# Attention key layout and energy matmuls regrouped per burst, with buffer counts trimmed to make room

A Trainium2 kernel in Tile, reviewed for correctness before it was run.

## The reference

~~~python
import numpy as np
import jax
import jax.numpy as jnp
def _softmax(x, axis=-1):
    return jax.nn.softmax(x, axis=axis)
def _gelu(x):
    return jax.nn.gelu(x, approximate=True)
def _silu(x):
    return jax.nn.silu(x)
def _sigmoid(x):
    return jax.nn.sigmoid(x)
def _layernorm(x, axis=-1, eps=1e-5):
    m = jnp.mean(x, axis=axis, keepdims=True)
    v = jnp.var(x, axis=axis, keepdims=True)
    return (x - m) / jnp.sqrt(v + eps)
def _scatter_add(tgt, idx, src, axis=0):
    return tgt.at[idx].add(src)
def _segment_sum(src, seg, n):
    return jax.ops.segment_sum(src, seg, n)
kernel_name = 'mk_conv_preact_d2_conv_nchw64_e1c7c7'
def setup_inputs(seed: int = 0):
    np.random.seed(seed)
    _w = jnp.asarray
    def _rec_inputs():
        import jax
        import jax.numpy as jnp
        _gk = jax.random.key(seed)
        x = -0.0006537 + 1.001 * jax.random.normal(jax.random.fold_in(_gk, 1), (4, 64, 96, 96), jnp.float32)
        return x
    x = _rec_inputs()
    def _L0_conv_setup():
        import jax, jax.numpy as jnp
        import numpy as np
        key = jax.random.key(seed)
        ks = jax.random.split(key, 10)
        B, C, H, W = (4, 64, 96, 96)
        C8 = C // 8
        R = C // 16
        s = 0.05
        return {'x': jax.random.normal(ks[0], (B, C, H, W), dtype=jnp.float32), 'wq': jax.random.normal(ks[1], (C8, C), dtype=jnp.float32) * s, 'bq': jnp.zeros((C8,), dtype=jnp.float32), 'wk': jax.random.normal(ks[2], (C8, C), dtype=jnp.float32) * s, 'bk': jnp.zeros((C8,), dtype=jnp.float32), 'wv': jax.random.normal(ks[3], (C, C), dtype=jnp.float32) * s, 'bv': jnp.zeros((C,), dtype=jnp.float32), 'ca_w1': jax.random.normal(ks[4], (R, C), dtype=jnp.float32) * s, 'ca_w2': jax.random.normal(ks[5], (C, R), dtype=jnp.float32) * s}
    _L0_conv_all = _L0_conv_setup()
    _L0_conv_in = {k: v for k, v in _L0_conv_all.items() if k in ('wq', 'bq', 'wk', 'bk', 'wv', 'bv', 'ca_w1', 'ca_w2', )}
    del _L0_conv_all
    def _L1_conv_setup():
        import jax, jax.numpy as jnp
        import numpy as np
        key = jax.random.key(seed)
        ks = jax.random.split(key, 5)
        B, C_in, C_out, H, W, k = (16, 64, 64, 256, 256, 16)
        scale = 1.0 / (C_in * C_out)
        return {'u': jax.random.normal(ks[0], (B, C_in, H, W), dtype=jnp.float32), 'W_pos_re': scale * jax.random.normal(ks[1], (C_in, C_out, k, k), dtype=jnp.float32), 'W_pos_im': scale * jax.random.normal(ks[2], (C_in, C_out, k, k), dtype=jnp.float32), 'W_neg_re': scale * jax.random.normal(ks[3], (C_in, C_out, k, k), dtype=jnp.float32), 'W_neg_im': scale * jax.random.normal(ks[4], (C_in, C_out, k, k), dtype=jnp.float32)}
    _L1_conv_all = _L1_conv_setup()
    _L1_conv_in = {k: v for k, v in _L1_conv_all.items() if k in ('W_pos_re', 'W_pos_im', 'W_neg_re', 'W_neg_im', )}
    del _L1_conv_all
    return {
        "x": x,
        "L0_conv_wq": _L0_conv_in["wq"],
        "L0_conv_bq": _L0_conv_in["bq"],
        "L0_conv_wk": _L0_conv_in["wk"],
        "L0_conv_bk": _L0_conv_in["bk"],
        "L0_conv_wv": _L0_conv_in["wv"],
        "L0_conv_bv": _L0_conv_in["bv"],
        "L0_conv_ca_w1": _L0_conv_in["ca_w1"],
        "L0_conv_ca_w2": _L0_conv_in["ca_w2"],
        "L1_conv_W_pos_re": _L1_conv_in["W_pos_re"],
        "L1_conv_W_pos_im": _L1_conv_in["W_pos_im"],
        "L1_conv_W_neg_re": _L1_conv_in["W_neg_re"],
        "L1_conv_W_neg_im": _L1_conv_in["W_neg_im"],
    }
def reference(x, L0_conv_wq, L0_conv_bq, L0_conv_wk, L0_conv_bk, L0_conv_wv, L0_conv_bv, L0_conv_ca_w1, L0_conv_ca_w2, L1_conv_W_pos_re, L1_conv_W_pos_im, L1_conv_W_neg_re, L1_conv_W_neg_im):
    import jax
    import jax.numpy as jnp
    def _L0_conv_ref(x, wq, bq, wk, bk, wv, bv, ca_w1, ca_w2):
        import jax, jax.numpy as jnp
        import numpy as np
        B, C, H, W = x.shape
        N = H * W
        q = jnp.einsum('bchw,oc->bohw', x, wq) + bq[None, :, None, None]
        k = jnp.einsum('bchw,oc->bohw', x, wk) + bk[None, :, None, None]
        v = jnp.einsum('bchw,oc->bohw', x, wv) + bv[None, :, None, None]
        Q = q.reshape(B, -1, N)
        K = k.reshape(B, -1, N)
        V = v.reshape(B, C, N)
        energy = jnp.einsum('bcn,bcm->bnm', Q, K)
        att = jax.nn.sigmoid(energy)
        out = jnp.einsum('bcm,bnm->bcn', V, att).reshape(B, C, H, W)
        out = out + x
        avg = out.mean(axis=(2, 3))
        mx = out.max(axis=(2, 3))
        def mlp(f):
            h = jax.nn.relu(jnp.einsum('bc,rc->br', f, ca_w1))
            return jnp.einsum('br,cr->bc', h, ca_w2)
        scale = jax.nn.sigmoid(mlp(avg) + mlp(mx))
        return out * scale[:, :, None, None]
    def _L1_conv_ref(u, W_pos_re, W_pos_im, W_neg_re, W_neg_im):
        import jax, jax.numpy as jnp
        import numpy as np
        B, C_in, H, W = u.shape
        C_out = W_pos_re.shape[1]
        k = W_pos_re.shape[2]
        W_half = W // 2 + 1
        k_h = min(k, H // 2)
        k_w = min(k, W_half)
        R_pos = (W_pos_re + 1j * W_pos_im)[:, :, :k_h, :k_w]
        R_neg = (W_neg_re + 1j * W_neg_im)[:, :, :k_h, :k_w]
        u_hat = jnp.fft.rfft2(u, norm='ortho')
        top = jnp.einsum('bchw,cohw->bohw', u_hat[:, :, :k_h, :k_w], R_pos)
        bot = jnp.einsum('bchw,cohw->bohw', u_hat[:, :, H - k_h:, :k_w], R_neg)
        v_hat = jnp.zeros((B, C_out, H, W_half), dtype=u_hat.dtype)
        v_hat = v_hat.at[:, :, :k_h, :k_w].set(top)
        v_hat = v_hat.at[:, :, H - k_h:, :k_w].set(bot)
        return jnp.fft.irfft2(v_hat, s=(H, W), norm='ortho')
    def _gn(v, G=32, eps=1e-5):
        B_, C_, H_, W_ = v.shape
        g = v.reshape(B_, G, C_ // G, H_, W_)
        m = jnp.mean(g, axis=(2, 3, 4), keepdims=True)
        s = jnp.var(g, axis=(2, 3, 4), keepdims=True)
        return ((g - m) / jnp.sqrt(s + eps)).reshape(v.shape)
    def _ln_c(v, eps=1e-6):
        m = jnp.mean(v, axis=1, keepdims=True)
        s = jnp.var(v, axis=1, keepdims=True)
        return (v - m) / jnp.sqrt(s + eps)
    def _ln_t(v, eps=1e-5):
        m = jnp.mean(v, axis=-1, keepdims=True)
        s = jnp.var(v, axis=-1, keepdims=True)
        return (v - m) / jnp.sqrt(s + eps)
    def _to_tokens(v):
        B_, C_, H_, W_ = v.shape
        return v.reshape(B_, C_, H_ * W_).transpose(0, 2, 1)
    def _from_tokens(t, like):
        B_, C_, H_, W_ = like.shape
        return t.transpose(0, 2, 1).reshape(B_, C_, H_, W_)
    x = x + _L0_conv_ref(_gn(x), L0_conv_wq, L0_conv_bq, L0_conv_wk, L0_conv_bk, L0_conv_wv, L0_conv_bv, L0_conv_ca_w1, L0_conv_ca_w2)
    x = x + _L1_conv_ref(_gn(x), L1_conv_W_pos_re, L1_conv_W_pos_im, L1_conv_W_neg_re, L1_conv_W_neg_im)
    return x
~~~

## The kernel before

This version passed the check below.

~~~python
from contextlib import ExitStack
import concourse.bass as bass
import concourse.tile as tile
from concourse import mybir
from concourse._compat import with_exitstack
F32 = mybir.dt.float32
F32R = mybir.dt.float32r
AF = mybir.ActivationFunctionType
ALU = mybir.AluOpType
AX = mybir.AxisListType
PSUM = bass.MemoryType.PSUM
P = 128
B, C, H, W = 4, 64, 96, 96
N = H * W
NPAIR = B // 2
C8 = C // 8
R = C // 16
KW = 16
KH = 32
NB = 512
NBLK = N // NB
NCH = N // P
BURST = 6
PART = 3
BURSTS = 2 * NCH // BURST
U = KH * KW * 6
UPAD = 26
STRIP = 8 * W
NSTRIP = N // STRIP
GN_EPS = 1e-5
FIRST = {"wq": P, "wk": P, "wv": P, "pav": P, "bq": 1, "bk": 1, "low": 2, "nhalf": 1, "bv": P}
SECOND = {"w1": 2 * R, "w2": P, "ident": P, "fw": 2 * KW, "fh": 4 * KH, "gh": H, "gw": 4 * W}
PLACE, _at = {}, 0
for _name, _n in {**FIRST, **SECOND}.items():
    PLACE[_name] = slice(_at, _at + _n)
    _at += _n
NCONST = _at
NFIRST = sum(FIRST.values())
@with_exitstack
def tile_kernel(ctx: ExitStack, tc: tile.TileContext, x, cst, spec, out):
    nc = tc.nc
    xf = x.rearrange("b c h w -> (b c) (h w)")
    outf = out.rearrange("b c h w -> (b c) (h w)")
    const = ctx.enter_context(tc.tile_pool(name="const", bufs=1))
    xpool = ctx.enter_context(tc.tile_pool(name="xpool", bufs=1))
    small = ctx.enter_context(tc.tile_pool(name="small", bufs=2))
    work = ctx.enter_context(tc.tile_pool(name="work", bufs=1))
    dram = ctx.enter_context(tc.tile_pool(name="dram", bufs=1, space=bass.MemoryType.DRAM))
    cs = const.tile([P, NCONST], F32, tag="cs", name="cs")
    nc.scalar.dma_start(cs[:, :NFIRST], cst[:, :NFIRST])
    xs = []
    for p in range(NPAIR):
        xt = xpool.tile([P, N], F32, tag=f"x{p}", name=f"x{p}")
        for s in range(9):
            cols = bass.ts(s, N // 9)
            queue = nc.scalar if p == 0 and s % 3 == 1 else nc.sync
            queue.dma_start(xt[:, cols], xf[bass.ts(p, P), cols])
        xs.append(xt)
    nc.scalar.dma_start(cs[:, NFIRST:], cst[:, NFIRST:])
    def named(name, rows=P):
        return cs[:rows, PLACE[name]]
    pav, nhalf, low_sb, ident = named("pav"), named("nhalf"), named("low"), named("ident")
    turn = [0]
    def evacuate(dst, src):
        turn[0] ^= 1
        if turn[0]:
            nc.vector.tensor_copy(dst, src)
        else:
            nc.scalar.copy(dst, src)
    def group_stats(stats, bank, name):
        mv = small.tile([P, 2], F32, tag="mv", name=f"mv_{name}")
        mr = small.tile([P, 2], F32, tag=f"mr_{name}", name=f"mr_{name}")
        t = small.tile([P, 1], F32, tag="t", name=f"t_{name}")
        def first():
            nc.vector.bn_aggr(mv, stats.rearrange("p s k -> p (s k)"))
        def second():
            pm = bank(f"pm_{name}")
            nc.tensor.matmul(pm[:, 0:1], pav, mv[:, 0:1], start=True, stop=True)
            nc.vector.tensor_copy(mr[:, 0:1], pm[:, 0:1])
            d = small.tile([P, 1], F32, tag="d", name=f"d_{name}")
            nc.vector.tensor_tensor(d, mv[:, 0:1], mr[:, 0:1], ALU.subtract)
            nc.vector.scalar_tensor_tensor(t, d, d, mv[:, 1:2], ALU.mult, ALU.add)
        def third():
            pv = bank(f"pv_{name}")
            nc.tensor.matmul(pv[:, 0:1], pav, t, start=True, stop=True)
            ve = small.tile([P, 1], F32, tag="ve", name=f"ve_{name}")
            nc.vector.tensor_scalar(ve, pv[:, 0:1], GN_EPS, None, ALU.add)
            nc.gpsimd.tensor_tensor(mr[:, 1:2], ve, nhalf, ALU.pow)
        return mr, [first, second, third]
    def normalize(dst, src, mr):
        nc.vector.tensor_scalar(dst, src, mr[:, 0:1], mr[:, 1:2], ALU.subtract, ALU.mult)
    class Layer1:
        def __init__(self, p, gate, bank, move, queues):
            self.p, self.gate, self.bank, self.move = p, gate, bank, move
            self.queues = queues
            self.stats = small.tile([P, 2 * NSTRIP, 6], F32, tag="stats1", name=f"stats1_{p}")
            self.xts = {}
            self.ad = dram.tile([H, 2 * KW, P], F32, tag=f"ad{p}", name=f"ad_{p}")
            self.ah = None
            self.vt = None
            self.vd = dram.tile([6, KH, KW * C], F32, tag=f"vd{p}", name=f"vd_{p}")
            self.outs = {}
        def result(self, s, old, load=True):
            p, cols = self.p, bass.ts(s, STRIP)
            if load:
                nc.sync.dma_start(old, xf[bass.ts(p, P), cols])
            nc.vector.scalar_tensor_tensor(xs[p][:, cols], xs[p][:, cols], self.gate, old,
                                           ALU.mult, ALU.add)
            for i in (2 * s, 2 * s + 1):
                nc.vector.bn_stats(self.stats[:, i, :], xs[p][:, bass.ts(i, STRIP // 2)])
        def stats_steps(self):
            p = self.p
            mr, steps = group_stats(self.stats, self.bank, f"l1_{p}")
            self.rs = small.tile([P, 3, 2], F32, tag="rs", name=f"rs_{p}")
            def spread():
                pr = self.bank(f"pr_{p}")
                for b in range(2):
                    for part in range(2):
                        nc.tensor.matmul(pr[bass.ts(part, C), bass.ts(b, 2)],
                                         ident[:, bass.ts(b, C)], mr, start=True, stop=True)
                v = pr[:, :4].rearrange("q (b t) -> q t b", t=2)
                m = small.tile([P, 2], F32, tag="m", name=f"m_{p}")
                nc.vector.tensor_scalar(m, v[:, 0, :], float(-H), None, ALU.mult)
                nc.vector.tensor_copy(self.rs[:, 0, :], v[:, 1, :])
                nc.vector.tensor_scalar(self.rs[:, 1, :], v[:, 1, :], -1.0, None, ALU.mult)
                nc.vector.tensor_tensor(self.rs[:, 2, :], m, self.rs[:, 0, :], ALU.mult)
            return steps + [spread]
        def transposes(self, r):
            pt = self.bank(f"pt_{self.p}_{r}")
            for i in range(4):
                nc.tensor.transpose(pt[:W, bass.ts(i, P)], xs[self.p][:, bass.ts(4 * r + i, W)],
                                    ident)
            self.xts[r] = work.tile([W, NB], F32, tag="xT", bufs=5, name=f"xT_{self.p}_{r}")
            self.move(self.xts[r], pt[:W, :])
        def along_w(self, m):
            pa = self.bank(f"pa_{self.p}_{m}")
            for g in range(4):
                nc.tensor.matmul(pa[bass.ts(g, 2 * KW), :], named("fw", W), self.xts[4 * m + g],
                                 start=True, stop=True)
            ae = work.tile([P, NB], F32, tag="ae", bufs=2, name=f"ae_{self.p}_{m}")
            self.move(ae, pa)
            if self.ah is None:
                self.ah = work.tile([P, 2 * KW * P], F32, tag="ah", name=f"ah_{self.p}")
            for g in range(4):
                self.queues[0].dma_start(
                    self.ad[16 * m + 4 * g:16 * m + 4 * g + 4].rearrange("i k c -> k i c"),
                    ae[bass.ts(g, 2 * KW), :].rearrange("k (i c) -> k i c", c=P))
            rows = bass.ts(m, 16)
            self.queues[0].dma_start(self.ah[rows, :], self.ad[rows].rearrange("h k c -> h (k c)"))
        def along_h(self, i):
            b, half = i // 2, i % 2
            ah = self.ah.rearrange("h (s k b c) -> h s k b c", k=KW, b=2, c=C)
            u = self.ut[:, :U].rearrange("q (h k s b) -> q h k s b", k=KW, s=3, b=2)
            if i == 0:
                nc.vector.memset(self.ut[:, U:], 0.0)
            pu = self.bank(f"pu_{self.p}_{i}")
            fh = named("fh", H)
            for k in range(KW // 2):
                for s in range(2):
                    for part in range(2):
                        first = KH * (2 - s - part)
                        nc.tensor.matmul(pu[bass.ts(part, C), bass.ts(k, 2 * KH)],
                                         ah[:H, s, half * (KW // 2) + k, b, :],
                                         fh[:, first:first + 2 * KH],
                                         start=(s == 0), stop=(s == 1))
            v = pu.rearrange("q (k s h) -> q k s h", s=2, h=KH)
            ks = bass.ts(half, KW // 2)
            nc.vector.tensor_scalar(u[:, :, ks, 1:3, b].rearrange("q h k s -> q k s h"), v,
                                    self.rs[:, 0, b:b + 1], None, ALU.mult)
            nc.vector.tensor_scalar(u[:, :, ks, 0, b].rearrange("q h k -> q k h"),
                                    v[:, :, 1, :], self.rs[:, 1, b:b + 1], None, ALU.mult)
        def constant_mode(self):
            for rows, slot, op in ((slice(0, C), 1, ALU.add), (slice(C, P), 2, ALU.add),
                                   (slice(C, P), 0, ALU.subtract)):
                at = self.ut[rows, 2 * slot:2 * slot + 2]
                nc.vector.tensor_tensor(at, at, self.rs[rows, 2, :], op)
        def weights(self, q):
            for g in range(4):
                nc.sync.dma_start(self.wts[4 * q + g], spec[4 * q + g])
        def mix(self, q, half):
            if self.vt is None:
                self.vt = work.tile([P, 2, KW, C], F32, tag="ah", name=f"vt_{self.p}")
            pv = self.bank(f"pv_{self.p}_{q}_{half}")
            for k in range(KW // 2):
                kw = half * (KW // 2) + k
                for g in range(4):
                    at = ((4 * q + g) * KW + kw) * 6
                    nc.tensor.matmul(pv[bass.ts(g, 32), bass.ts(k, C)], self.ut[:, at:at + 32],
                                     self.wts[4 * q + g][:, bass.ts(kw, C)],
                                     start=True, stop=True)
            vm = self.vms[q]
            self.move(vm[:, bass.ts(half, NB)], pv)
            if half == 0:
                return
            for g in range(4):
                self.queues[g % 2].dma_start(self.vd[:, 4 * q + g, :], vm[32 * g:32 * g + 6, :])
            if q % 4 == 3:
                rows = slice(4 * q - 12, 4 * q + 4)
                vd = self.vd.rearrange("(s b) h m -> b h s m", b=2)
                for b in range(2):
                    for part in range(2):
                        to = 64 * b + 32 * part
                        self.queues[part].dma_start(
                            self.vt[to + rows.start:to + rows.stop, :, :, :].rearrange(
                                "h e k o -> h e (k o)"),
                            vd[b, rows, 1 - part:3 - part, :])
        def back_h(self, which):
            HQ = H // 4
            pz = [self.bank(f"pz_{self.p}_{b}_{m}") for b, m in which]
            for i in range(16):
                for j in range(4):
                    for n, (b, m) in enumerate(which):
                        rows = bass.ts(b, 2 * KH)
                        nc.tensor.matmul(
                            pz[n][bass.ts(j, 2 * KW), bass.ts(i, HQ)],
                            self.vt[rows, :, :, 16 * m + i].rearrange("q e k -> q (e k)"),
                            cs[rows, PLACE["gh"]][:, bass.ts(j, HQ)], start=True, stop=True)
            for n, (b, m) in enumerate(which):
                at = C * b + 16 * m
                self.move(self.z[:, :, at:at + 16].rearrange("q h m -> q m h"),
                          pz[n][:, :16 * HQ].rearrange("q (m h) -> q m h", h=HQ))
        def back_w(self, i, x1d):
            s = i // 2
            cols = bass.ts(s, STRIP)
            if i % 2 == 0:
                self.old = work.tile([P, STRIP], F32, tag="old", bufs=2, name=f"x1_{self.p}_{s}")
                nc.sync.dma_start(self.old, x1d[:, cols])
            py = self.bank(f"py_{self.p}_{i}")
            nc.tensor.matmul(py[:, :4 * W], self.z[:, i, :], named("gw"), start=True, stop=True)
            o = self.old[:, bass.ts(i % 2, 4 * W)]
            nc.vector.tensor_tensor(o, py[:, :4 * W], o, ALU.add)
            if i % 2:
                nc.sync.dma_start(outf[bass.ts(self.p, P), cols], self.old)
    with tc.tile_pool(name="kv", bufs=1) as kvp, \
            tc.tile_pool(name="q", bufs=2) as qp, \
            tc.tile_pool(name="att", bufs=2) as attp, \
            tc.tile_pool(name="ps_s", bufs=1, space=PSUM) as ps_s, \
            tc.tile_pool(name="ps_a", bufs=2, space=PSUM) as ps_a:
        eb = [ps_s.tile([P, PART, NB], F32, tag=f"e{i}", name=f"e{i}") for i in range(2)]
        kT = kvp.tile([P, NCH // 2, P], F32R, tag="kT", name="kT")
        vT = kvp.tile([P, NCH, P], F32, tag="vT", name="vT")
        def bank_a(name):
            return ps_a.tile([P, NB], F32, tag="a", name=name)
        def halves(src, bias, name):
            u = qp.tile([P, NB], F32, tag="full", name=f"full_{name}", bufs=1)
            h = qp.tile([P, NB], F32R, tag="high", name=f"high_{name}")
            nc.vector.tensor_scalar(u, src, bias, None, ALU.add)
            nc.vector.tensor_copy(h, u)
            return u, h
        mark = [None]
        def low_or_high(dst, u, h, is_low):
            mark[0] = nc.vector.scalar_tensor_tensor(dst, h.bitcast(F32), is_low, u,
                                                     ALU.mult, ALU.add)
        def later(step):
            with tc.issue_after(mark[0].ins):
                step()
        def keys(p, s):
            pp = bank_a(f"pk_{p}_{s}")
            nc.tensor.matmul(pp, named("wk"), xs[p][:, bass.ts(s, NB)], start=True, stop=True)
            ku, kh = halves(pp, named("bk"), f"k_{p}_{s}")
            for e in range(2):
                rows = slice(64 * e, 64 * e + 64)
                of_e = [t[rows, :].rearrange("p (a e m) -> p a e m", e=2, m=P)[:, :, e, :]
                        for t in (ku, kh)]
                low_or_high(kT[rows, 2 * s:2 * s + 2, :], *of_e, low_sb[rows, 1:2])
        def values_of(p, s):
            pp = bank_a(f"pv_{p}_{s}")
            for i in range(4):
                nc.tensor.matmul(pp[:, bass.ts(i, P)], xs[p][:, bass.ts(4 * s + i, P)],
                                 named("wv"), start=True, stop=True)
            nc.vector.tensor_tensor(
                vT[:, 4 * s:4 * s + 4, :], pp.rearrange("p (i m) -> p i m", m=P),
                named("bv").unsqueeze(1).to_broadcast([P, 4, P]), ALU.add)
        def queries(p, n):
            pq = bank_a(f"pq_{p}_{n}")
            nc.tensor.matmul(pq, named("wq"), xs[p][:, bass.ts(n, NB)], start=True, stop=True)
            qu, qh = halves(pq, named("bq"), f"q_{p}_{n}")
            q = qp.tile([P, NB], F32R, tag="q", name=f"q_{p}_{n}")
            low_or_high(q, qu, qh, low_sb[:, 0:1])
            return q
        def energies(p, n, g, q):
            for i in range(BURST):
                t = BURST * g + i
                r = 32 * (t % 4)
                nc.tensor.matmul(eb[i // PART][:, i % PART, :], kT[r:r + 32, t // 4, :],
                                 q[r:r + 32, :], start=True, stop=True)
            at = attp.tile([P, BURST, NB], F32, tag="att", name=f"at_{p}_{n}_{g}")
            for h in range(BURST // PART):
                nc.scalar.activation(at[:, bass.ts(h, PART), :], eb[h], AF.Sigmoid)
            return at
        def attend(acc, g, at):
            for i in range(BURST):
                j, b = (BURST * g + i) // 2, i % 2
                half = slice(b * C, (b + 1) * C)
                nc.tensor.matmul(acc[half, :], vT[:, j, half], at[:, i, :],
                                 start=(j == 0), stop=(j == NCH - 1))
        def stats_of(p):
            stats = small.tile([P, NBLK, 6], F32, tag="stats", name=f"stats0_{p}")
            mr, steps = group_stats(stats, bank_a, f"l0_{p}")
            each = [lambda s=s: nc.vector.bn_stats(stats[:, s, :], xs[p][:, bass.ts(s, NB)])
                    for s in range(NBLK)]
            norm = [lambda s=s: normalize(xs[p][:, bass.ts(s, NB)], xs[p][:, bass.ts(s, NB)], mr)
                    for s in range(NBLK)]
            return each + steps, norm
        sums = [small.tile([P, NBLK], F32, tag=f"sums{p}", name=f"sums_{p}") for p in range(2)]
        maxs = [small.tile([P, NBLK], F32, tag=f"maxs{p}", name=f"maxs_{p}") for p in range(2)]
        def after(p):
            f = small.tile([P, 2], F32, tag="f", name=f"f_{p}")
            hid = small.tile([2 * R, 2], F32, tag="hid", name=f"hid_{p}")
            gate = small.tile([P, 1], F32, tag="gate", name=f"gate_{p}")
            def means():
                tot = small.tile([P, 1], F32, tag="tot", name=f"tot_{p}")
                nc.vector.tensor_reduce(tot, sums[p], AX.X, ALU.add)
                nc.vector.tensor_scalar(f[:, 0:1], tot, 1.0 / N, None, ALU.mult)
                nc.vector.tensor_reduce(f[:, 1:2], maxs[p], AX.X, ALU.max)
            def hidden():
                ph = bank_a(f"ph_{p}")
                nc.tensor.matmul(ph[:2 * R, 0:2], named("w1"), f, start=True, stop=True)
                nc.vector.tensor_scalar(hid, ph[:2 * R, 0:2], 0.0, None, ALU.max)
            def gates():
                pg = bank_a(f"pg_{p}")
                nc.tensor.matmul(pg[:, 0:2], named("w2", 2 * R), hid, start=True, stop=True)
                gsum = small.tile([P, 1], F32, tag="gsum", name=f"gsum_{p}")
                nc.vector.tensor_reduce(gsum, pg[:, 0:2], AX.X, ALU.add)
                nc.scalar.activation(gate, gsum, AF.Sigmoid)
            return gate, [means, hidden, gates]
        each, norm0 = stats_of(0)
        for step in each:
            step()
        norm0[0]()
        norm0[1]()
        keys(0, 0)
        q = queries(0, 0)
        values_of(0, 0)
        later(norm0[2])
        keys(0, 1)
        values_of(0, 1)
        T = NPAIR * NBLK * BURSTS
        mid = [[] for _ in range(T)]
        end = [[] for _ in range(T)]
        for s in range(2, NBLK):
            end[s - 2] += [lambda s=s: keys(0, s)]
            mid[s - 1] += [lambda s=s: values_of(0, s)]
            if s + 1 < NBLK:
                end[s - 2] += [lambda s=s: later(norm0[s + 1])]
        each, norm1 = stats_of(1)
        for i, step in enumerate(each + norm1):
            end[(2 + i // 3) * BURSTS + 2] += [lambda step=step: later(step)]
        last = (NBLK - 1) * BURSTS
        for s in range(NBLK):
            t = last + -(-(4 * s + 1) // 3)
            end[t] += [lambda s=s: keys(1, s)]
            mid[t + 1] += [lambda s=s: values_of(1, s)]
        first = NBLK * BURSTS
        def place(offset, every, steps):
            for i, step in enumerate(steps):
                end[first + offset + every * i] += [lambda step=step: later(step)]
        gate, steps = after(0)
        place(2, 2, steps)
        old_of = lambda s: work.tile([P, STRIP], F32, tag="old", bufs=2, name=f"old_0_{s}")
        l1 = Layer1(0, gate, bank_a, lambda dst, src: nc.vector.tensor_copy(dst, src),
                    (nc.sync, nc.sync))
        x1d = dram.tile([P, N], F32, tag="x1", name="x1d")
        place(9, 3, [lambda s=s: (l1.result(s, old_of(s)), nc.sync.dma_start(
            x1d[:, bass.ts(s, STRIP)], xs[0][:, bass.ts(s, STRIP)])) for s in range(NSTRIP)])
        place(13, 2, [lambda r=r: l1.transposes(r) for r in range(H // 4)])
        place(22, 8, [lambda m=m: l1.along_w(m) for m in range(H // 16)])
        place(64, 2, l1.stats_steps())
        def workspace():
            ws = xpool.tile([P, N], F32, tag="x0", name="ws")
            l1.ut = ws[:, :U + UPAD]
            at = 3104
            l1.wts = [ws[:, at + 1024 * i:at + 1024 * (i + 1)] for i in range(4)] * (KH // 4)
            l1.vms = [ws[:, at + 4096:at + 5120]] * (KH // 4)
            l1.z = ws[:, at:at + 3072].rearrange("q (h m) -> q h m", m=P)
        place(76, 1, [workspace])
        place(80, 4, [lambda i=i: l1.along_h(i) for i in range(4)])
        place(98, 1, [l1.constant_mode])
        place(100, 10, [lambda q=q: l1.weights(q) for q in range(KH // 4)])
        for half in range(2):
            place(106 + 3 * half, 10, [lambda q=q, half=half: l1.mix(q, half)
                                       for q in range(KH // 4)])
        place(200, 4, [lambda i=i: l1.back_h([(i % 2, i // 2)]) for i in range(8)])
        place(244, 3, [lambda i=i: l1.back_w(i, x1d) for i in range(H // 4)])
        at = energies(0, 0, 0, q)
        qn = None
        for t in range(T):
            p, n, g = t // (NBLK * BURSTS), t // BURSTS % NBLK, t % BURSTS
            nxt = None
            if t + 1 < T:
                p1, n1, g1 = (t + 1) // (NBLK * BURSTS), (t + 1) // BURSTS % NBLK, (t + 1) % BURSTS
                if g1 == 0:
                    q = qn
                nxt = energies(p1, n1, g1, q)
            for step in mid[t]:
                step()
            if g == 0:
                acc = bank_a(f"acc_{p}_{n}")
            attend(acc, g, at)
            at = nxt
            if g == BURSTS - 4 and t + 4 < T:
                m = t // BURSTS + 1
                qn = queries(m // NBLK, m % NBLK)
            for step in end[t]:
                step()
            if g == BURSTS - 1:
                blk = xs[p][:, bass.ts(n, NB)]
                nc.vector.scalar_tensor_tensor(blk, acc, 1.0, blk, ALU.mult, ALU.add,
                                               accum_out=sums[p][:, n:n + 1])
                mark[0] = nc.vector.tensor_reduce(maxs[p][:, n:n + 1], blk, AX.X, ALU.max)
        gate, steps = after(1)
        for step in steps:
            step()
    with tc.tile_pool(name="tail", bufs=1) as tail, \
            tc.tile_pool(name="ps1", bufs=8, space=PSUM) as ps:
        def bank(name):
            return ps.tile([P, NB], F32, tag="b", name=name)
        l1 = Layer1(1, gate, bank, evacuate, (nc.scalar, nc.gpsimd))
        x_again = xpool.tile([P, N], F32, tag="x0", name="x_again")
        for s in range(9):
            cols = bass.ts(s, N // 9)
            nc.sync.dma_start(x_again[:, cols], xf[bass.ts(1, P), cols])
        l1.ut = tail.tile([P, U + UPAD], F32, tag="u", name="u_1")
        l1.wts = [tail.tile([P, KW * C], F32, tag="wt", bufs=12, name=f"wt_{i}")
                  for i in range(12)]
        l1.vms = [tail.tile([P, KW * C], F32, tag="vm", bufs=3, name=f"vm_{q}")
                  for q in range(KH // 4)]
        l1.z = tail.tile([P, H // 4, P], F32, tag="z", name="z_1")
        for s in range(NSTRIP):
            l1.result(s, x_again[:, bass.ts(s, STRIP)], load=False)
            l1.transposes(2 * s)
            l1.transposes(2 * s + 1)
            if s % 2:
                l1.along_w(s // 2)
        for step in l1.stats_steps():
            step()
        for q in range(3):
            l1.weights(q)
        w_late = xpool.tile([P, N], F32, tag="x0", name="w_late")
        l1.wts += [w_late[:, bass.ts(i, KW * C)] for i in range(8)]
        l1.weights(3)
        l1.weights(4)
        for i in range(4):
            l1.along_h(i)
        l1.constant_mode()
        for q in range(KH // 4):
            if q < 3:
                l1.wts += [tail.tile([P, KW * C], F32, tag="wt", bufs=12, name=f"wt_{q}_{g}")
                           for g in range(4)]
                l1.weights(q + 5)
            l1.mix(q, 0)
            l1.mix(q, 1)
        for i in range(4):
            l1.back_h([(0, i), (1, i)])
        HG = 4
        for g in range(H // 4 // HG):
            py = [bank(f"py_{g}_{j}") for j in range(4)]
            for i in range(HG):
                for j in range(4):
                    rows = bass.ts(j, 2 * KW)
                    nc.tensor.matmul(py[j][:, bass.ts(i, W)], l1.z[rows, HG * g + i, :],
                                     named("gw")[rows, bass.ts(j, W)], start=True, stop=True)
            cols = bass.ts(g, 4 * HG * W)
            part = xs[1][:, cols].rearrange("q (i j w) -> q j i w", j=4, w=W)
            for j in range(4):
                nc.vector.tensor_tensor(
                    part[:, j, :, :], py[j][:, :HG * W].rearrange("q (i w) -> q i w", w=W),
                    part[:, j, :, :], ALU.add)
            (nc.sync, nc.scalar)[g % 2].dma_start(outf[bass.ts(1, P), cols], xs[1][:, cols])
def _constants(l0):
    import numpy as np
    kh = np.r_[0:KH // 2, H - KH // 2:H]
    kw = np.arange(KW)
    tw = 2 * np.pi * ((np.arange(W)[:, None] * kw) % W) / W
    th = 2 * np.pi * ((np.arange(H)[:, None] * kh) % H) / H
    cw, sw, ch, sh = np.cos(tw), np.sin(tw), np.cos(th), np.sin(th)
    ortho = 1.0 / np.sqrt(H * W)
    twice = np.where(kw == 0, 1.0, 2.0)[:, None] * ortho
    row = np.arange(P)
    a = np.zeros((P, NCONST), np.float32)
    def put(name, what, rows=slice(0, P)):
        a[rows, PLACE[name]] = what
    for name, w, bias in (("wq", "wq", "bq"), ("wk", "wk", "bk")):
        for col in range(P):
            b, o = col // 32 % 2, col % C8
            a[b * C:(b + 1) * C, PLACE[name].start + col] = l0[w][o]
            a[col, PLACE[bias].start] = l0[bias][o]
    for b in range(2):
        rows = slice(b * C, (b + 1) * C)
        a[rows, PLACE["wv"].start + b * C:PLACE["wv"].start + (b + 1) * C] = l0["wv"].T
        a[rows, PLACE["w1"].start + b * R:PLACE["w1"].start + (b + 1) * R] = l0["ca_w1"].T
        a[b * R:(b + 1) * R, PLACE["w2"].start + b * C:PLACE["w2"].start + (b + 1) * C] = \
            l0["ca_w2"].T
    put("bv", np.tile(l0["bv"], 2)[None, :])
    put("pav", np.kron(np.eye(P // 2), np.full((2, 2), 0.5)))
    put("low", -np.stack([row // 8 % 2, row // 16 % 2], 1))
    put("nhalf", -0.5)
    put("ident", np.eye(P))
    put("fw", np.concatenate([cw, -sw], 1) * ortho, slice(0, W))
    put("fh", np.concatenate([-ch, sh, ch, -sh], 1), slice(0, H))
    gh = np.concatenate([ch.T, sh.T], 0).reshape(2 * KH, H // 4, 4).transpose(0, 2, 1)
    put("gh", np.tile(gh.reshape(2 * KH, H), (2, 1)))
    put("gw", np.kron(np.eye(4), np.concatenate([twice * cw.T, -twice * sw.T], 0)))
    return a
def kernel(**inputs):
    import numpy as np
    import concourse.bacc as bacc
    from concourse.bass_utils import run_bass_kernel_spmd
    given = {k: np.asarray(a) for k, a in inputs.items()}
    l0 = {k[len("L0_conv_"):]: a for k, a in given.items() if k.startswith("L0_conv_")}
    rows = [np.stack([given[f"L1_conv_W_{s}_re"], given[f"L1_conv_W_{s}_im"]])
            .transpose(3, 0, 1, 4, 2) for s in ("pos", "neg")]
    sent = {
        "x": given["x"],
        "cst": _constants(l0),
        "spec": np.concatenate(rows).reshape(KH, P, KW * C),
    }
    nc = bacc.Bacc("TRN2", target_bir_lowering=False, num_devices=1)
    arrays, args = {}, []
    for name, a in sent.items():
        arrays[f"in_{name}_dram"] = np.ascontiguousarray(a)
        args.append(nc.dram_tensor(f"in_{name}_dram", a.shape, mybir.dt.from_np(a.dtype),
                                   kind="ExternalInput").ap())
    args.append(nc.dram_tensor("out_0_dram", (B, C, H, W), F32, kind="ExternalOutput").ap())
    with tile.TileContext(nc) as tc:
        tile_kernel(tc, *args)
    r = run_bass_kernel_spmd(nc, [arrays], core_ids=[0])
    return r.results[0]["out_0_dram"]
~~~

## The change

Each burst covers three key chunks for two images, and the change balances its score matmuls over the PE's four 32-row groups. Chunk 0 of a burst lives on partitions 0-63, chunk 1 on 64-127, and chunk 2 is stored on all 128 so that its query columns can be split in half between the two row pairs. Every row group then streams 768 columns per burst. The larger `kT` is paid for by one buffer fewer each for `xT` and `high`.

~~~diff
--- before.py
+++ after.py
@@ -129,9 +129,9 @@
             pt = self.bank(f"pt_{self.p}_{r}")
             for i in range(4):
                 nc.tensor.transpose(pt[:W, bass.ts(i, P)], xs[self.p][:, bass.ts(4 * r + i, W)],
                                     ident)
-            self.xts[r] = work.tile([W, NB], F32, tag="xT", bufs=5, name=f"xT_{self.p}_{r}")
+            self.xts[r] = work.tile([W, NB], F32, tag="xT", bufs=4, name=f"xT_{self.p}_{r}")
             self.move(self.xts[r], pt[:W, :])
         def along_w(self, m):
             pa = self.bank(f"pa_{self.p}_{m}")
             for g in range(4):
@@ -236,15 +236,15 @@
             tc.tile_pool(name="att", bufs=2) as attp, \
             tc.tile_pool(name="ps_s", bufs=1, space=PSUM) as ps_s, \
             tc.tile_pool(name="ps_a", bufs=2, space=PSUM) as ps_a:
         eb = [ps_s.tile([P, PART, NB], F32, tag=f"e{i}", name=f"e{i}") for i in range(2)]
-        kT = kvp.tile([P, NCH // 2, P], F32R, tag="kT", name="kT")
+        kT = kvp.tile([P, BURSTS, 2, P], F32R, tag="kT", name="kT")
         vT = kvp.tile([P, NCH, P], F32, tag="vT", name="vT")
         def bank_a(name):
             return ps_a.tile([P, NB], F32, tag="a", name=name)
         def halves(src, bias, name):
             u = qp.tile([P, NB], F32, tag="full", name=f"full_{name}", bufs=1)
-            h = qp.tile([P, NB], F32R, tag="high", name=f"high_{name}")
+            h = qp.tile([P, NB], F32R, tag="high", name=f"high_{name}", bufs=1)
             nc.vector.tensor_scalar(u, src, bias, None, ALU.add)
             nc.vector.tensor_copy(h, u)
             return u, h
         mark = [None]
@@ -257,13 +257,13 @@
         def keys(p, s):
             pp = bank_a(f"pk_{p}_{s}")
             nc.tensor.matmul(pp, named("wk"), xs[p][:, bass.ts(s, NB)], start=True, stop=True)
             ku, kh = halves(pp, named("bk"), f"k_{p}_{s}")
-            for e in range(2):
-                rows = slice(64 * e, 64 * e + 64)
-                of_e = [t[rows, :].rearrange("p (a e m) -> p a e m", e=2, m=P)[:, :, e, :]
-                        for t in (ku, kh)]
-                low_or_high(kT[rows, 2 * s:2 * s + 2, :], *of_e, low_sb[rows, 1:2])
+            for i in range(4):
+                g, k = divmod(4 * s + i, 3)
+                rows = (slice(0, 64), slice(64, P), slice(0, P))[k]
+                low_or_high(kT[rows, g, k // 2, :], ku[rows, bass.ts(i, P)],
+                            kh[rows, bass.ts(i, P)], low_sb[rows, 1:2])
         def values_of(p, s):
             pp = bank_a(f"pv_{p}_{s}")
             for i in range(4):
                 nc.tensor.matmul(pp[:, bass.ts(i, P)], xs[p][:, bass.ts(4 * s + i, P)],
@@ -278,13 +278,17 @@
             q = qp.tile([P, NB], F32R, tag="q", name=f"q_{p}_{n}")
             low_or_high(q, qu, qh, low_sb[:, 0:1])
             return q
         def energies(p, n, g, q):
-            for i in range(BURST):
-                t = BURST * g + i
-                r = 32 * (t % 4)
-                nc.tensor.matmul(eb[i // PART][:, i % PART, :], kT[r:r + 32, t // 4, :],
-                                 q[r:r + 32, :], start=True, stop=True)
+            half = NB // 2
+            right, left = slice(half, NB), slice(0, half)
+            for k, group, cols in ((2, 1, right), (0, 0, slice(0, NB)), (1, 1, slice(0, NB)),
+                                   (2, 0, left)):
+                for b in range(2):
+                    i = 2 * k + b
+                    rows = bass.ts(2 * group + b, 32)
+                    nc.tensor.matmul(eb[i // PART][:, i % PART, cols], kT[rows, g, k // 2, :],
+                                     q[rows, cols], start=True, stop=True)
             at = attp.tile([P, BURST, NB], F32, tag="att", name=f"at_{p}_{n}_{g}")
             for h in range(BURST // PART):
                 nc.scalar.activation(at[:, bass.ts(h, PART), :], eb[h], AF.Sigmoid)
             return at
~~~

## The check

The check is the build for the chip, then a run in the instruction-level simulator with its race detector on. The run must end, and the outputs must be finite and agree with the reference within bounds. The ways it can end:

A. it passes
B. a data race: two accesses to the same memory (SBUF, PSUM or DRAM) that nothing orders, a PSUM bank conflict among them
C. a semaphore race: a wait that different increments can meet, or an increment or clear that is not ordered with a wait and can change what the wait sees
D. deadlock or hang: instructions wait on each other for ever, whether the build finds the cycle, the simulator stops, or the run times out
E. NaN or inf turns up in an output or on the way
F. wrong values: finite, but they differ from the reference by more than the check allows
G. a read of memory that was never written or still holds another tile's data, or an access out of bounds
H. the build refuses the kernel: no space, an operand or instruction that the hardware rules do not allow, or a check of the builder such as low-precision accumulation
I. the chip stops the program with an error

## The review, before the run

**Key layout.** `keys` writes chunk `4*s+i` at `g, k = divmod(4 * s + i, 3)`. The largest index is 71, so g is at most 23, inside `[P, BURSTS, 2, P]`. Slot 0 takes k=0 on rows 0-63 and k=1 on rows 64-127. Slot 1 takes k=2 on all rows. `energies` reads (k=0, group 0), (k=1, group 1) and (k=2, both groups), so every byte read was written. `wk` and `wq` repeat with `col // 32 % 2`, so both 64-row halves hold the same two images. The `low` pattern repeats every 32 rows. All DVE operands start at the same partition (0 or 64).

**Output mapping.** `i = 2 * k + b` matches `attend`, where j = 3g + i//2 and b = i%2. Left and right columns agree between `q` and `eb`.

**PSUM bits.** Chunk 2 writes one bank with two `start=True` matmuls on disjoint columns. The second clears bits, not data, and nothing accumulates. `values_of` already does this with four.

**Row tiles in one bank.** Row groups 64/96 write the right half and groups 0/32 the left half of the same banks. The Trainium skill's PSUM page warns of different row tiles in one bank at once. Here the left half is issued last, behind a 512-column matmul on its own row group, while the right half is a 256-column matmul issued first. They do not overlap.

**kT reuse for p=1.** `keys(1, s)` is traced at burst offset ceil((4s+1)/3). By then energies up to chunk 3·offset+5 ≥ 4s+6 are traced, past the 4s+3 needed. Each chunk still owns its storage. In the first block, burst g needs s = (3g+2)//4 ≤ g, which is already traced.

**`high` with one slot.** `full` already had one slot and the same lifetime. No new wait.

**`xT` with four slots.** This is a doubtful place. `transposes(4m+4)` is placed at offset 21+8m, before `along_w(m)` at 22+8m. Its copy now waits for the slot of `xT_{4m}`, which `along_w(m)` frees. Meanwhile `pt` holds one of two `ps_a` slots and `acc` the other, so `pa` must wait for `acc`.

`acc` needs only `q` of its own block, `eb`, `att`, `kT` and `vT`, none of which waits on the blocked copy. The block can finish, its `scalar_tensor_tensor` frees `acc`, `pa` is next in tag order, and the chain clears. For m=1 the wait runs from offset 30 to the end of burst 47. No `queries` or new `acc` falls between offsets 21+8m and 22+8m for any m (bursts 21/22, 5/6 and 13/14 of their blocks). `issue_after` edges point only backwards. This is a stall, not a cycle, provided the scheduler passes over the blocked copy. In the tail, `along_w` follows each four transposes directly.

**SBUF space.** This deserves the least trust. Bytes per partition, rounding tiles to 32:

| Pool | Bytes |
|---|---|
| const | 6208 |
| xpool | 73728 |
| small | 3776 |
| work | 34816 |
| kv | 61440 |
| q | 8192 |
| att | 24576 |
| Total | 212736 |

The Trainium skill's SBUF page gives about 208 KiB usable, or about 212,800, leaving less than 100 bytes. The old total was 210688. `kT` adds 6144 and the trims return 4096. Without either trim it would not fit. Coarser rounding or a further reservation would break it. The tail pool is smaller than the pools it replaces.

**PSUM space.** Still 6 + 2 banks.

**Ordering on `eb`.** The first matmuls now write `eb[1]`, so they wait for the previous burst's second sigmoid. That costs overlap only; Tile orders it.

**Numerics.** The same high/low products are summed over the same 32 rows. Nothing changes.

Chances: A 67%, B 4%, C 1%, D 11%, E 1%, F 2%, G 1%, H 12%, I 1%

Forecast: A

## The result

The version failed with a data race.

~~~text
PsumBankConflict: PSUM bank conflict (core 0): PE WRITE(e1_108) and the earlier PE WRITE(e1_108) both use PSUM bank 4, partitions 0-31, and nothing orders them: the earlier instruction is PE instruction #14 and engine PE is only synchronized with PE instructions through #8. PSUM collision: two Tensor Engine matmuls from different row tiles (stationary operands at SBUF partitions 64 and 0, tiling mode 32x128) write the same PSUM bank quadrant (partitions 0-127 and 0-127) without ordering. The PE array runs different row tiles of one tiling mode concurrently; on trn2 this is NRT error 1004 (PSUM_COLLISION) at 4 or more fp32 columns per matmul and silently wrong sums at 1-2 columns. Order the two with a semaphore wait, or put them on different banks. (neuron-cc's scheduler fences such pairs, in a pass concourse does not run; Tile serializes the accesses to each PSUM bank.)
Prior Instruction I-207 :  PE Matmult wait:S[DVE_49]>=35 out=[dt.float32@e1_108_set+768:[[1536, 128], [1, 256]]] in=[dt.float32r@q_0_0_167_set+33024:[[512, 32], [1, 256]], dt.float32r@kT_109_set+393344:[[6144, 32], [1, 128]]] start_tensor_calc=True stop_tensor_calc=True tile_size=(32, 128) tile_position=(64, 0) 
Current Instruction I-213 :  PE Matmult out=[dt.float32@e1_108_set+512:[[1536, 128], [1, 256]]] in=[dt.float32r@q_0_0_167_set:[[512, 32], [1, 256]], dt.float32r@kT_109_set+128:[[6144, 32], [1, 128]]] start_tensor_calc=True stop_tensor_calc=True tile_size=(32, 128) tile_position=(0, 0) 
~~~

## The repair

A later version passed the same check. Against the failing version:

~~~diff
--- before.py
+++ after.py
@@ -90,11 +90,11 @@
     def normalize(dst, src, mr):
         nc.vector.tensor_scalar(dst, src, mr[:, 0:1], mr[:, 1:2], ALU.subtract, ALU.mult)
     class Layer1:
-        def __init__(self, p, gate, bank, move, queues):
+        def __init__(self, p, gate, bank, move, queues, weight_queue):
             self.p, self.gate, self.bank, self.move = p, gate, bank, move
-            self.queues = queues
+            self.queues, self.weight_queue = queues, weight_queue
             self.stats = small.tile([P, 2 * NSTRIP, 6], F32, tag="stats1", name=f"stats1_{p}")
-            self.xts = {}
+            self.xts, self.moved, self.move_rows = {}, [], None
             self.ad = dram.tile([H, 2 * KW, P], F32, tag=f"ad{p}", name=f"ad_{p}")
             self.ah = None
             self.vt = None
@@ -106,8 +106,11 @@
                 nc.sync.dma_start(old, xf[bass.ts(p, P), cols])
             nc.vector.scalar_tensor_tensor(xs[p][:, cols], xs[p][:, cols], self.gate, old,
                                            ALU.mult, ALU.add)
+            if load:
+                self.measure(s)
+        def measure(self, s):
             for i in (2 * s, 2 * s + 1):
-                nc.vector.bn_stats(self.stats[:, i, :], xs[p][:, bass.ts(i, STRIP // 2)])
+                nc.vector.bn_stats(self.stats[:, i, :], xs[self.p][:, bass.ts(i, STRIP // 2)])
         def stats_steps(self):
             p = self.p
             mr, steps = group_stats(self.stats, self.bank, f"l1_{p}")
@@ -130,15 +133,21 @@
             for i in range(4):
                 nc.tensor.transpose(pt[:W, bass.ts(i, P)], xs[self.p][:, bass.ts(4 * r + i, W)],
                                     ident)
-            self.xts[r] = work.tile([W, NB], F32, tag="xT", bufs=4, name=f"xT_{self.p}_{r}")
-            self.move(self.xts[r], pt[:W, :])
+            self.xts[r] = work.tile([W, NB], F32, tag="xT", bufs=5, name=f"xT_{self.p}_{r}")
+            if self.move_rows is None:
+                self.move(self.xts[r], pt[:W, :])
+            elif r < 8:
+                self.move_rows(self.xts[r], pt[:W, :])
+            else:
+                with tc.issue_after(self.moved[r // 4 - 2].ins):
+                    self.move_rows(self.xts[r], pt[:W, :])
         def along_w(self, m):
             pa = self.bank(f"pa_{self.p}_{m}")
             for g in range(4):
                 nc.tensor.matmul(pa[bass.ts(g, 2 * KW), :], named("fw", W), self.xts[4 * m + g],
                                  start=True, stop=True)
             ae = work.tile([P, NB], F32, tag="ae", bufs=2, name=f"ae_{self.p}_{m}")
-            self.move(ae, pa)
+            self.moved.append((self.move_rows or self.move)(ae, pa))
             if self.ah is None:
                 self.ah = work.tile([P, 2 * KW * P], F32, tag="ah", name=f"ah_{self.p}")
             for g in range(4):
@@ -176,31 +185,38 @@
                 nc.vector.tensor_tensor(at, at, self.rs[rows, 2, :], op)
         def weights(self, q):
             for g in range(4):
-                nc.sync.dma_start(self.wts[4 * q + g], spec[4 * q + g])
+                self.weight_queue.dma_start(self.wts[4 * q + g], spec[4 * q + g])
         def mix(self, q, half):
             if self.vt is None:
                 self.vt = work.tile([P, 2, KW, C], F32, tag="ah", name=f"vt_{self.p}")
             pv = self.bank(f"pv_{self.p}_{q}_{half}")
-            for k in range(KW // 2):
-                kw = half * (KW // 2) + k
+            for k in range(KW // 4):
+                kw = half * (KW // 2) + 2 * k
                 for g in range(4):
                     at = ((4 * q + g) * KW + kw) * 6
-                    nc.tensor.matmul(pv[bass.ts(g, 32), bass.ts(k, C)], self.ut[:, at:at + 32],
-                                     self.wts[4 * q + g][:, bass.ts(kw, C)],
+                    nc.tensor.matmul(pv[bass.ts(g, 32), bass.ts(k, 2 * C)],
+                                     self.ut[:, at:at + 32],
+                                     self.wts[4 * q + g][:, kw * C:(kw + 2) * C],
                                      start=True, stop=True)
             vm = self.vms[q]
             self.move(vm[:, bass.ts(half, NB)], pv)
             if half == 0:
                 return
+            blocks = vm.rearrange("q (t k o) -> q t k o", k=2, o=C)
             for g in range(4):
-                self.queues[g % 2].dma_start(self.vd[:, 4 * q + g, :], vm[32 * g:32 * g + 6, :])
+                for k in range(2):
+                    first = 32 * g + 6 * k
+                    self.queues[k].dma_start(
+                        self.vd[:, 4 * q + g, :].rearrange(
+                            "r (t k o) -> r t k o", k=2, o=C)[:, :, k, :],
+                        blocks[first:first + 6, :, k, :])
             if q % 4 == 3:
                 rows = slice(4 * q - 12, 4 * q + 4)
                 vd = self.vd.rearrange("(s b) h m -> b h s m", b=2)
                 for b in range(2):
                     for part in range(2):
                         to = 64 * b + 32 * part
-                        self.queues[part].dma_start(
+                        self.queues[0].dma_start(
                             self.vt[to + rows.start:to + rows.stop, :, :, :].rearrange(
                                 "h e k o -> h e (k o)"),
                             vd[b, rows, 1 - part:3 - part, :])
@@ -219,6 +235,25 @@
                 at = C * b + 16 * m
                 self.move(self.z[:, :, at:at + 16].rearrange("q h m -> q m h"),
                           pz[n][:, :16 * HQ].rearrange("q (m h) -> q m h", h=HQ))
+        def back_h_wide(self, i):
+            b, e, half = i // 4, i // 2 % 2, i % 2
+            rows, ks = bass.ts(b, 2 * KH), bass.ts(half, KW // 2)
+            pz = self.bank(f"pz_{self.p}_{i}")
+            nc.tensor.matmul(pz[:H, :], cs[rows, PLACE["gh"]],
+                             self.vt[rows, e, ks, :].rearrange("q k o -> q (k o)"),
+                             start=True, stop=True)
+            zt = work.tile([P, NB], F32, tag="ae", bufs=2, name=f"zt_{self.p}_{i}")
+            self.move(zt[:H, :], pz[:H, :])
+            if i == 0:
+                self.zd = dram.tile([H, 2, 2 * KW, C], F32, tag="zd", name=f"zd_{self.p}")
+            first = e * KW + half * (KW // 2)
+            nc.sync.dma_start(self.zd[:, b, first:first + KW // 2, :],
+                              zt[:H, :].rearrange("h (k o) -> h k o", o=C))
+            if i % 4 == 3:
+                for j in range(4):
+                    nc.sync.dma_start(
+                        self.z[bass.ts(j, 2 * KW), :, bass.ts(b, C)],
+                        self.zd[bass.ts(j, H // 4), b, :, :].rearrange("h k o -> k h o"))
         def back_w(self, i, x1d):
             s = i // 2
             cols = bass.ts(s, STRIP)
@@ -237,13 +272,14 @@
             tc.tile_pool(name="ps_s", bufs=1, space=PSUM) as ps_s, \
             tc.tile_pool(name="ps_a", bufs=2, space=PSUM) as ps_a:
         eb = [ps_s.tile([P, PART, NB], F32, tag=f"e{i}", name=f"e{i}") for i in range(2)]
-        kT = kvp.tile([P, BURSTS, 2, P], F32R, tag="kT", name="kT")
+        kT = kvp.tile([P, NCH // 2, P], F32R, tag="kT", name="kT")
         vT = kvp.tile([P, NCH, P], F32, tag="vT", name="vT")
         def bank_a(name):
             return ps_a.tile([P, NB], F32, tag="a", name=name)
         def halves(src, bias, name):
-            u = qp.tile([P, NB], F32, tag="full", name=f"full_{name}", bufs=1)
-            h = qp.tile([P, NB], F32R, tag="high", name=f"high_{name}", bufs=1)
+            shape = [P, src.shape[-1]]
+            u = qp.tile(shape, F32, tag="full", name=f"full_{name}", bufs=1)
+            h = qp.tile(shape, F32R, tag="high", name=f"high_{name}")
             nc.vector.tensor_scalar(u, src, bias, None, ALU.add)
             nc.vector.tensor_copy(h, u)
             return u, h
@@ -256,13 +292,14 @@
                 step()
         def keys(p, s):
             pp = bank_a(f"pk_{p}_{s}")
-            nc.tensor.matmul(pp, named("wk"), xs[p][:, bass.ts(s, NB)], start=True, stop=True)
-            ku, kh = halves(pp, named("bk"), f"k_{p}_{s}")
-            for i in range(4):
-                g, k = divmod(4 * s + i, 3)
-                rows = (slice(0, 64), slice(64, P), slice(0, P))[k]
-                low_or_high(kT[rows, g, k // 2, :], ku[rows, bass.ts(i, P)],
-                            kh[rows, bass.ts(i, P)], low_sb[rows, 1:2])
+            src = xs[p][:, bass.ts(s, NB)].rearrange("p (a e m) -> p e a m", e=2, m=P)
+            for e in range(2):
+                cols = bass.ts(e, P // 2)
+                nc.tensor.matmul(pp[cols, :NB // 2], named("wk")[:, cols], src[:, e, :, :],
+                                 start=True, stop=True)
+            ku, kh = halves(pp[:, :NB // 2], named("bk"), f"k_{p}_{s}")
+            low_or_high(kT[:, 2 * s:2 * s + 2, :].rearrange("p a m -> p (a m)"), ku, kh,
+                        low_sb[:, 1:2])
         def values_of(p, s):
             pp = bank_a(f"pv_{p}_{s}")
             for i in range(4):
@@ -279,15 +316,11 @@
             low_or_high(q, qu, qh, low_sb[:, 0:1])
             return q
         def energies(p, n, g, q):
-            half = NB // 2
-            right, left = slice(half, NB), slice(0, half)
-            for k, group, cols in ((2, 1, right), (0, 0, slice(0, NB)), (1, 1, slice(0, NB)),
-                                   (2, 0, left)):
-                for b in range(2):
-                    i = 2 * k + b
-                    rows = bass.ts(2 * group + b, 32)
-                    nc.tensor.matmul(eb[i // PART][:, i % PART, cols], kT[rows, g, k // 2, :],
-                                     q[rows, cols], start=True, stop=True)
+            for i in range(BURST):
+                t = BURST * g + i
+                r = 32 * (t % 4)
+                nc.tensor.matmul(eb[i // PART][:, i % PART, :], kT[r:r + 32, t // 4, :],
+                                 q[r:r + 32, :], start=True, stop=True)
             at = attp.tile([P, BURST, NB], F32, tag="att", name=f"at_{p}_{n}_{g}")
             for h in range(BURST // PART):
                 nc.scalar.activation(at[:, bass.ts(h, PART), :], eb[h], AF.Sigmoid)
@@ -363,7 +396,7 @@
         place(2, 2, steps)
         old_of = lambda s: work.tile([P, STRIP], F32, tag="old", bufs=2, name=f"old_0_{s}")
         l1 = Layer1(0, gate, bank_a, lambda dst, src: nc.vector.tensor_copy(dst, src),
-                    (nc.sync, nc.sync))
+                    (nc.sync, nc.sync), nc.sync)
         x1d = dram.tile([P, N], F32, tag="x1", name="x1d")
         place(9, 3, [lambda s=s: (l1.result(s, old_of(s)), nc.sync.dma_start(
             x1d[:, bass.ts(s, STRIP)], xs[0][:, bass.ts(s, STRIP)])) for s in range(NSTRIP)])
@@ -384,7 +417,7 @@
         for half in range(2):
             place(106 + 3 * half, 10, [lambda q=q, half=half: l1.mix(q, half)
                                        for q in range(KH // 4)])
-        place(200, 4, [lambda i=i: l1.back_h([(i % 2, i // 2)]) for i in range(8)])
+        place(200, 3, [lambda i=i: l1.back_h_wide(i) for i in range(8)])
         place(244, 3, [lambda i=i: l1.back_w(i, x1d) for i in range(H // 4)])
         at = energies(0, 0, 0, q)
         qn = None
@@ -419,7 +452,8 @@
             tc.tile_pool(name="ps1", bufs=8, space=PSUM) as ps:
         def bank(name):
             return ps.tile([P, NB], F32, tag="b", name=name)
-        l1 = Layer1(1, gate, bank, evacuate, (nc.scalar, nc.gpsimd))
+        l1 = Layer1(1, gate, bank, evacuate, (nc.sync, nc.scalar), nc.gpsimd)
+        l1.move_rows = lambda dst, src: nc.scalar.copy(dst, src)
         x_again = xpool.tile([P, N], F32, tag="x0", name="x_again")
         for s in range(9):
             cols = bass.ts(s, N // 9)
@@ -436,6 +470,8 @@
             l1.transposes(2 * s + 1)
             if s % 2:
                 l1.along_w(s // 2)
+        for s in range(NSTRIP):
+            l1.measure(s)
         for step in l1.stats_steps():
             step()
         for q in range(3):
~~~

## Which parts matter

Each of these was run through the same check:

- the repair without its part at lines 133 to 179 (from `self.xts[r] = work.tile([W, NB], F32, tag="xT", bufs=4, name=f"xT_{sel`) of the failing version: passed the check
- the repair without its part at lines 184 to 203 (from `for k in range(KW // 2):`) of the failing version: passed the check
- only the part of the repair at lines 222 to 246 (from `def back_w(self, i, x1d):`) of the failing version: was refused by the build ("IndexError: too many indices for AP: access pattern is 3-dimensional, but 4 were indexed /   line 550, in kernel: tile_kernel(tc, *args) /   line 356, in tile_kernel: keys(0, 0)")
- only the part of the repair at lines 259 to 366 (from `nc.tensor.matmul(pp, named("wk"), xs[p][:, bass.ts(s, NB)], start=True`) of the failing version: was refused by the build ("AssertionError: tensor_scalar free size mismatch: AP[0] has 512 elements per partition, AP[1] has 256 elements per partition /   line 527, in kernel: tile_kernel(tc, *args) /   line 333, in tile_kernel: keys(0, 0)")
- the repair without its part at lines 222 to 246 (from `def back_w(self, i, x1d):`) of the failing version: was refused by the build ("AssertionError: tensor_scalar free size mismatch: AP[0] has 512 elements per partition, AP[1] has 256 elements per partition /   line 546, in kernel: tile_kernel(tc, *args) /   line 349, in tile_kernel: keys(0, 0)")
- the repair without its part at lines 259 to 366 (from `nc.tensor.matmul(pp, named("wk"), xs[p][:, bass.ts(s, NB)], start=True`) of the failing version: was refused by the build ("IndexError: too many indices for AP: access pattern is 3-dimensional, but 4 were indexed /   line 569, in kernel: tile_kernel(tc, *args) /   line 372, in tile_kernel: keys(0, 0)")

## Why

**The fault.** In `energies`, the scores of chunk 2 of a burst are written, for each image `b`, by two matmuls into one PSUM bank from different PE row tiles. The loop tuple has `(2, 1, right)` first and `(2, 0, left)` last. Both use the same `i = 2 * k + b`, hence the same bank `eb[i // PART][:, i % PART, :]`, but `rows = bass.ts(2 * group + b, 32)` differs by 64 partitions.

**Matching the message.** For k=2, b=0, i is 4, so the target is `eb[1][:, 1, ...]`. The right half starts at 512 + 256 = 768, which is the printed `e1_108_set+768`. The left half starts at 512, which is `e1_108_set+512`. `eb[0]` takes three banks and `eb[1]` the next three, so inner index 1 is bank 4.

The stationary operands give the trip. `kT_109_set+393344` is 64 · 6144 + 128, so partition 64, g=0, slot 1. `kT_109_set+128` is partition 0, g=0, slot 1. With `q_0_0` this is the first call, `at = energies(0, 0, 0, q)`. I-207 and I-213 are its first and seventh matmuls.

The number #14 fits code order. Thirteen matmuls come first: two for statistics, one for `keys(0, 0)`, one for `queries`, four for `values_of(0, 0)`, one for `keys(0, 1)` and four for `values_of(0, 1)`. By that count #8 is the last matmul of `values_of(0, 0)`.

**Why nothing orders them.** Both writers are PE instructions on disjoint columns. The only consumer of the bank is the sigmoid, which follows both. I-213 is printed without any wait, and PE's last known synchronisation reaches only #8. Program order on PE is not accepted as an order between different row tiles of one tiling mode that write one PSUM bank and quadrant. The pair for b=1 (rows 96 and 32, bank 5) has the same form; no message for it is shown.

The version before did not have this shape. There each matmul of a burst had its own bank. A bank was written again only in the next burst, after the sigmoid had read it.

**The repair.** The restored `energies` loop issues one 512-column matmul per bank, with `r = 32 * (t % 4)`. That leaves one row tile per bank within a burst, so it cures the fault and does not merely quiet the checker. It gives up the split of chunk 2 over the row groups.

The `kT` shape `[P, NCH // 2, P]` and a `keys` that fills it must come with it. The runs show the coupling. The part at lines 222 to 246 and the part at lines 259 to 366 are each refused by the build alone, and the repair is refused without either. The errors concern the dimensions of `kT` and the 256-column `halves`, so those runs cannot isolate the `energies` lines. The arithmetic above does.

**What has nothing to do with it.** The repair passes without lines 133 to 179, so `bufs=5` on `xT` and `move_rows` are not needed. It passes without lines 184 to 203, the paired `mix`. Leaving out both at once is not run. `back_h_wide`, the queue changes, `measure` and the second `high` buffer do not touch the `eb` banks; each alone is not run.

A smaller repair would restore only the old `kT`, `keys` and `energies`, keeping the reduced buffer counts (not run). The full revert is the version before, which passed.

**Not settled.** The message says Tile serializes accesses to each PSUM bank, yet no wait stands between these two. The evidence does not show why.

## On a chip

The hazard is real: the Trainium skill's PSUM page reports that two TensorE writes from different row tiles of one tiling mode into one bank and quadrant raise error 1004 at four or more fp32 columns, and these matmuls write 256. Whether this pair would overlap in time is not shown: a 512-column matmul on the later one's row group is issued between them, but nothing in the code guarantees the spacing.

## The review in hindsight

The review found the exact pair and the rule, then closed the suspicion wrongly. The step was: "Here the left half is issued last, behind a 512-column matmul on its own row group, while the right half is a 256-column matmul issued first. They do not overlap." That is an estimate of timing, used where the check asks for an ordering.

What would have shown it: between the two writes of `eb[1][:, 1, ...]` no other engine reads or writes the bank. The sigmoid is the first consumer and comes after both, so no semaphore wait arises that would tell the later matmul the earlier one has finished. With the cited rule, that was enough to choose B, which received 4%.

Read again, the layout, the index mapping and the `xT` reasoning show no fault, though the run stopped in the first call of `energies` and did not test them to the end. The build of the failing version went through, so neither the SBUF total nor the four `xT` slots stopped it.

## What to carry to other kernels

When a change splits one output bank's columns between matmuls, compare the start partitions of their stationary operands. Different row tiles of one tiling mode writing one PSUM bank and quadrant need a wait or an explicit drain between them or separate banks, even when their columns are disjoint and both are on the PE queue. Between such writes, issue order and an estimate of streaming time are not an ordering; look for an explicit drain, or for an instruction of another engine that waits for the first write to complete and that the second write in turn waits for.
